# A change to a kernel

A Trainium2 kernel in raw Bass. Each change is traced through the code before it is run; then its result is given, and at the end why.

## The inputs

The reference program's inputs, by name, type and shape:

~~~text
x: float32 [32, 256, 256]
ctx_1024: float32 [32, 256, 256]
itok_BxS2_4_31999: int32 [32, 256]
ctxb_2048x64: float32 [32, 256, 64]
L0_xattn_A: float32 [64, 64]
L0_xattn_Bmat: float32 [256, 64]
L0_xattn_Cmat: float32 [64, 256]
L0_xattn_W_in: float32 [256, 256]
L0_xattn_b_in: float32 [256]
L0_xattn_W_qkv: float32 [768, 256]
L0_xattn_b_qkv: float32 [768]
L0_xattn_W_o: float32 [256, 256]
L0_xattn_b_o: float32 [256]
L0_xattn_W_prog: float32 [256, 64]
L0_xattn_b_prog: float32 [256]
L0_xattn_g1: float32 [256]
L0_xattn_beta1: float32 [256]
L0_xattn_g2: float32 [256]
L0_xattn_beta2: float32 [256]
~~~

## The kernel

This version passes the check below. Parts that the changes do not touch are left out, as marked.

~~~python
from contextlib import ExitStack
import concourse.bass as bass
from concourse import mybir
F32 = mybir.dt.float32
F32R = mybir.dt.float32r
ALU = mybir.AluOpType
ACT = mybir.ActivationFunctionType
AX = mybir.AxisListType
P = 128
EPS = 1e-5
def xattn_seq_kernel(nc, x, ctx_in, itok, probs, A, Bmat, Cmat, W_in, b_in, W_qkv, b_qkv, W_o, b_o,
                     W_prog, b_prog, g1, beta1, g2, beta2, out):
    B, T, H = x.shape
    S = A.shape[0]
    PR = probs.shape[2]
    HD = 32
    NH = H // HD
    NG = H // P
    NJ = P // HD
    NC = T // P
    SCALE = float(HD) ** -0.5
    TQ = P // B
    BS = 16
    TO = T // 4
    GB = 4
    NK = TO // BS
    assert 2 * S == P and NK * 2 * GB == B and NK % 2 == 0
    stack = ExitStack()
    with stack:
        def sb(name, shape, dt=F32):
            return stack.enter_context(nc.sbuf_tensor(name, shape, dt))
        def sem(name):
            return stack.enter_context(nc.semaphore(name))
        def sem2(name):
            return [sem(f"{name}{i}") for i in range(2)]
        ident = sb("ident", [P, P])
        sel_head = sb("sel_head", [P, NH], F32R)
        ones_hd = sb("ones_hd", [P, HD])
        minus_half = sb("minus_half", [P, 4])
        count_start = sb("count_start", [1, 5])
        wT = sb("wT", [P, NG, 3 * H])
        woT = sb("woT", [P, NG, H])
        wu_raw = sb("wu_raw", [P, NG, S])
        wu = sb("wu", [P, NG, S])
# ... lines 45 to 50 left out
        bqk = sb("bqk", [P, 4])
# ... lines 52 to 63 left out
        rstd1 = sb("rstd1", [P, 2, 4])
        xn = sb("xn", [P, 2, NC, H])
        cn = sb("cn", [P, 2, NC, H])
        xnT = sb("xnT", [P, NG, T])
        cnT = sb("cnT", [P, NG, T])
        qk32 = sb("qk32", [P, 2, NG, T])
        qk_hi = sb("qk_hi", [P, 2, NG, T], F32R)
        qk_lo = sb("qk_lo", [P, 2, NG, T], F32R)
        q_stack = [sb(f"q_stack{i}", [P, NJ, NG, T], F32R) for i in range(2)]
        k_stack = [sb(f"k_stack{i}", [P, NJ, NG, T], F32R) for i in range(2)]
        v_sb = sb("v_sb", [P, 2, NC, H])
        neg_max = sb("neg_max", [P, NC, NH])
        neg_maxT = sb("neg_maxT", [P, T], F32R)
        probs_exp = [sb(f"probs_exp{i}", [P, NC, NH, T]) for i in range(1)]
        rsum = sb("rsum", [P, NG, T])
        oT = rsum
        x1 = sb("x1", [P, NC, H])
        stat2 = sb("stat2", [P, 2, 6])
        mv2 = sb("mv2", [P, 2, 2])
        nmean2 = sb("nmean2", [P, 2])
        rstd2 = sb("rstd2", [P, 2])
        xn2 = sb("xn2", [P, NC, H])
        xn2T = sb("xn2T", [P, NG, T])
        mod_b = sb("mod_b", [P, 2, H])
        resid = sb("resid", [P, B, NC, H])
        spare = iter(range(3, B))
        def in_resid(rows, a, width):
            return resid[0:rows, next(spare)].rearrange("p c h -> p (c h)")[:, 0:a * width]\
                .rearrange("p (a w) -> p a w", a=a)
# ... lines 93 to 105 left out
        unit = [stack.enter_context(nc.psum_tensor(f"unit{i}", [P, NJ, T], F32)) for i in range(2)]
        bank = [stack.enter_context(nc.psum_tensor(f"bank{i}", [P, 2, T], F32)) for i in range(4)]
        bank_x, bank_c, bank_o, bank_sum = bank
        mod_dram = nc.dram_tensor("mod_scratch", [B, H], F32).ap()
# ... lines 110 to 112 left out
        consts_pool = sem("consts_pool")
        consts_dve = sem("consts_dve")
# ... lines 115 to 124 left out
        cT_done = sem("cT_done")
        q_psum = sem("q_psum")
        k_psum = sem("k_psum")
        v_psum = sem("v_psum")
        q_done = sem("q_done")
        k_done = sem("k_done")
        v_done = sem("v_done")
        q_split = sem("q_split")
        k_split = sem("k_split")
        stack_in = sem2("stack_in")
        score_psum = sem("score_psum")
        max_done = sem("max_done")
        maxT_psum = sem("maxT_psum")
        maxT_done = sem("maxT_done")
        logit_psum = sem("logit_psum")
        exp_done = sem("exp_done")
        pv_psum = sem("pv_psum")
        rsum_done = sem("rsum_done")
        oT_done = sem("oT_done")
        y_psum = sem("y_psum")
        x1_done = sem("x1_done")
        stats2_done = sem("stats2_done")
        norm2_done = sem("norm2_done")
        resid_done = sem("resid_done")
        x2T_psum = sem("x2T_psum")
        x2T_done = sem("x2T_done")
        u_psum = sem("u_psum")
        u_done = sem("u_done")
# ... lines 153 to 166 left out
        def wait(eng, s, value):
            if isinstance(value, int) and value <= 0:
                return
            eng.wait_ge(s, value)
        def wait_apart(eng, s, value):
            if isinstance(value, int) and value <= 0:
                return
            eng.wait_ge(s, value)
            if not isinstance(value, int):
                eng.nop(nofuse=True)
        def slots(eng, one_slot):
            for s in range(-4, 3):
                one_slot(s, s // 2, s % 2)
            with eng.Fori(1, B // 2 - 3) as i:
                one_slot(2 * i + 1, i, 1)
                one_slot(2 * i + 2, i + 1, 0)
            for s in range(B - 5, B + 1):
                one_slot(s, s // 2, s % 2)
        def has(s, lead):
            return not isinstance(s, int) or 0 <= s + lead < B
        block = stack.enter_context(nc.Block())
        @block.sync
        def _(sp):
# ... lines 190 to 207 left out
            def load_xc(b, parity):
                wait_apart(sp, norm1_done, b - 1)
                wait_apart(sp, resid_pre, b - 1)
                sp.dma_start(x_in[:, parity], x[b].rearrange("(c p) h -> p c h", p=P)
                             if isinstance(b, int) else
                             x[bass.ds(b, 1)].rearrange("a (c p) h -> p (a c) h", p=P)).then_inc(xc_in[parity], 16)
                sp.dma_start(c_in[:, parity], ctx_in[b].rearrange("(c p) h -> p c h", p=P)
                             if isinstance(b, int) else
                             ctx_in[bass.ds(b, 1)].rearrange("a (c p) h -> p (a c) h", p=P)).then_inc(xc_in[parity], 16)
            sp.dma_start(prob_in, probs.rearrange("b (k t) s -> (b k) (t s)", k=TQ)).then_inc(probs_in, 16)
            for dst, src in loads:
                sp.dma_start(dst, src, allow_slow_non_contiguous=True).then_inc(weights_in, 16)
            def one_slot(s, pair, parity):
                other = 1 - parity
                if has(s, 4):
                    load_xc(s + 4, parity)
                if isinstance(s, int) and s == 0:
                    sp.wait_ge(set_e, 12)
                    sp.dma_start(mod_dram, mod_rows[:]).then_inc(mod_out, 16)
                    sp.wait_ge(mod_out, 16)
                if has(s, -1):
                    wait_apart(sp, resid_done, s - 2)
                    sp.dma_start(mod_b[:, other, :],
                                 (mod_dram[s - 1:s] if isinstance(s, int) else mod_dram[bass.ds(s - 1, 1)])
                                 .broadcast_to([P, H])).then_inc(mod_in[other], 16)
                if has(s, 1):
                    wait_apart(sp, logit_psum, 4 * s)
                    for n, (ready, dst) in enumerate(((q_split, q_stack), (k_split, k_stack))):
                        wait_apart(sp, ready, s + 2)
                        for r in range(4):
                            lo = (r % 2) if n == 0 else (r // 2)
                            src = (qk_lo if lo else qk_hi)[:, n].bitcast(F32).rearrange("p g t -> p (g t)")
                            sp.dma_start(dst[other][HD * r:HD * r + HD].bitcast(F32)
                                         .rearrange("p j g t -> p j (g t)"), src).then_inc(stack_in[other], 16)
            slots(sp, one_slot)
            for c in range(T // TO):
                with sp.Fori(0, NK) as k:
                    for g in range(2):
                        wait_apart(sp, out_done[g], NK * c + k + 2)
                        sp.dma_start(out[bass.ds(2 * GB * k + GB * g, GB), TO * c:TO * c + TO].rearrange("b t h -> t b h"),
                                     out_tile[g][TO * (c % 2):TO * (c % 2) + TO]).then_inc(stored[g], 16)
            for g in range(2):
                sp.wait_ge(stored[g], 16 * (B // (2 * GB) * (T // TO) + 1))
        @block.gpsimd
        def _(pool):
            pool.memset(ident[:], 0.0).then_inc(consts_pool, 1)
            pool.memset(sel_batch[:], 1.0 / T).then_inc(consts_pool, 1)
            pool.wait_ge(consts_pool, 2)
            pool.affine_select(out=ident[:], in_=ident[:], compare_op=ALU.not_equal, fill=1.0, base=0,
                               pattern=[[-1, P]], channel_multiplier=1).then_inc(consts_pool, 1)
            pool.affine_select(out=sel_batch[:], in_=sel_batch[:], compare_op=ALU.is_ge, fill=0.0, base=0,
                               pattern=[[-TQ, B]], channel_multiplier=1).then_inc(consts_pool, 1)
            pool.wait_ge(consts_pool, 4)
            pool.affine_select(out=sel_batch[:], in_=sel_batch[:], compare_op=ALU.is_ge, fill=0.0, base=TQ - 1,
                               pattern=[[TQ, B]], channel_multiplier=-1).then_inc(consts_pool, 1)
            pool.wait_ge(consts_pool, 5)
            pool.wait_ge(consts_dve, 2)
            pool.wait_ge(set_e, 13)
            def one_slot(s, pair, parity):
                other = 1 - parity
                if has(s, 1):
                    if has(s, 0):
                        wait(pool, stack_in[parity], 128 * (pair + 1))
                    for n, (ready, split) in enumerate(((q_done, q_split), (k_done, k_split))):
                        wait(pool, ready, s + 2)
                        pool.tensor_tensor(qk_lo[:, n], qk32[:, n], qk_hi[:, n].bitcast(F32), ALU.subtract)\
                            .then_inc(split, 1)
                if has(s, 3):
                    wait(pool, stats1_done, s + 4)
                    pool.tensor_tensor(rstd1[:, other], rstd1[:, other], minus_half[:], ALU.pow)\
                        .then_inc(pool_pow1, 1)
                    wait(pool, pool_pow1, s + 4)
                    wait(pool, xT_psum, s + 2)
                    wait_apart(pool, cT_psum, s + 2)
                    for n, (src, dst) in enumerate(((x_in, xn), (c_in, cn))):
                        for c in range(NC):
                            m = 2 * n + c
                            last = pool.tensor_scalar(dst[:, other, c], src[:, other, c],
                                                      nmean1[:, other, m:m + 1], rstd1[:, other, m:m + 1],
                                                      ALU.add, ALU.mult)
                    last.then_inc(norm1_done, 1)
                    for c in range(NC):
                        dst = resid[:, s + 3, c] if isinstance(s, int) else resid[:, bass.ds(s + 3, 1), c]
                        a = x_in[:, other, c]
                        bb = bo[:]
                        if not isinstance(s, int):
                            a = a.unsqueeze(1)
                            bb = bb.unsqueeze(1)
                        last = pool.tensor_tensor(dst, a, bb, ALU.add)
                    last.then_inc(resid_pre, 1)
                if has(s, -1):
                    wait(pool, stats2_done, s)
                    pool.tensor_tensor(rstd2[:], rstd2[:], minus_half[:, 0:2], ALU.pow).then_inc(pool_pow2, 1)
                    wait(pool, pool_pow2, s)
                    wait_apart(pool, x2T_psum, s - 1)
                    for c in range(NC):
                        last = pool.tensor_scalar(xn2[:, c], x1[:, c], nmean2[:, c:c + 1], rstd2[:, c:c + 1],
                                                  ALU.add, ALU.mult)
                    last.then_inc(norm2_done, 1)
                if has(s, -1):
                    wait(pool, mod_in[other], 16 * (pair + parity))
                    for c in range(NC):
                        dst = resid[:, s - 1, c] if isinstance(s, int) else resid[:, bass.ds(s - 1, 1), c]
                        a, bb = x1[:, c], mod_b[:, other]
                        if not isinstance(s, int):
                            a, bb = a.unsqueeze(1), bb.unsqueeze(1)
                        last = pool.tensor_tensor(dst, a, bb, ALU.add)
                    last.then_inc(resid_done, 1)
            slots(pool, one_slot)
            def load_u(k, h):
                wait_apart(pool, z_ready, BS * (k - 1) + 1)
                pool.tensor_copy(ring[S:P, BS * h:BS * h + BS, :], yu[S:P, bass.ds(BS * k, BS), :]).then_inc(u_loaded, 1)
            pool.wait_ge(resid_done, B)
            pool.wait_ge(cT_psum, B)
            pool.wait_ge(u_done, B)
            load_u(0, 0)
            load_u(1, 1)
            with pool.Fori(1, T // (2 * BS)) as i:
                for h in range(2):
                    load_u(2 * i + h, h)
        @block.scalar
        def _(act):
            act.wait_ge(set_e, 13)
            def copy_v(s, pair, parity):
                if has(s, 1):
                    wait(act, v_psum, s + 2)
                    wait(act, pv_psum, s)
                    act.activation(v_sb[:, 1 - parity], bank_c[:], ACT.Identity).then_inc(v_done, 1)
            def one_slot(s, pair, parity):
                other = 1 - parity
                if has(s, 1):
                    wait(act, xT_psum, s + 2)
                    wait(act, q_psum, s + 1)
                    act.activation(xnT[:], bank_x[:], ACT.Identity).then_inc(xT_done, 1)
                    wait(act, cT_psum, s + 2)
                    wait(act, v_psum, s + 1)
                    act.activation(cnT[:], bank_c[:], ACT.Identity).then_inc(cT_done, 1)
                    for n, (ready, split, done, bnk) in enumerate(((q_psum, q_split, q_done, bank_x),
                                                                   (k_psum, k_split, k_done, bank_c))):
                        wait(act, ready, s + 2)
                        wait(act, split, s + 1)
                        if has(s, 0):
                            wait(act, stack_in[parity], 128 * (pair + 1))
                        for dst in (qk32, qk_hi):
                            for g in range(NG):
                                last = act.activation(dst[:, n, g], bnk[:, g], ACT.Identity,
                                                      bias=bqk[:, 2 * n + g:2 * n + g + 1])
                        last.then_inc(done, 1)
                if has(s, 0):
                    for n in range(4):
                        g, c = divmod(n, 2)
                        wait(act, logit_psum, 4 * s + n + 1)
                        if n == 0:
                            wait(act, pv_psum, s)
                        act.activation(probs_exp[0][:, c, NJ * g:NJ * g + NJ], unit[n % 2][:], ACT.Exp,
                                       scale=SCALE).then_inc(exp_done, 1)
                        if n == 0:
                            copy_v(s, pair, parity)
                else:
                    copy_v(s, pair, parity)
                if has(s, -1):
                    wait(act, x2T_psum, s)
                    wait(act, u_psum, s - 1)
                    act.activation(xn2T[:], bank_x[:], ACT.Identity).then_inc(x2T_done, 1)
                    wait(act, u_psum, s)
                    dst = yu[S:P, :, s - 1:s] if isinstance(s, int) else yu[S:P, :, bass.ds(s - 1, 1)]
                    act.activation(dst, bank_c[S:P, 0, :].unsqueeze(2), ACT.Identity,
                                   bias=bu[S:P, :]).then_inc(u_done, 1)
            slots(act, one_slot)
            act.wait_ge(x2T_done, B)
            act.wait_ge(u_psum, B)
            act.activation(xn2T[0:1, 0, 0:1], xn2T[0:1, 0, 0:1], ACT.Silu)
            with act.Fori(0, T // (2 * BS)) as i:
                for h in range(2):
                    act.wait_ge(ring_free, 2 * i + h + 1)
                    for j in range(BS):
                        act.wait_ge(z_ready, 2 * BS * i + BS * h + j + 1)
                        act.activation(ring[0:S, BS * h + j, :], bank[j % 2][0:S, 0, 0:B], ACT.Silu)\
                            .then_inc(y_ready, 1)
        @block.vector
        def _(dve):
            dve.memset(ones_hd[:], 1.0).then_inc(consts_dve, 1)
            dve.memset(minus_half[:], -0.5)
            dve.memset(rsum[:], 0.0).then_inc(consts_dve, 1)
            for g in range(2):
                dve.memset(count_start[:, 2 * g:2 * g + 1], 0.0).then_inc(out_done[g], 1)
                dve.memset(count_start[:, 2 * g + 1:2 * g + 2], 0.0).then_inc(stored[g], 16)
            dve.memset(count_start[:, 4:5], 0.0).then_inc(ring_free, 2)
            dve.wait_ge(consts_dve, 2)
            dve.tensor_copy(neg_maxT[:], rsum[:, 0]).then_inc(consts_dve, 1)
            dve.wait_ge(consts_pool, 3)
            dve.tensor_copy(sel_head[:], ident[:, 0:NH]).then_inc(consts_dve, 1)
            dve.wait_ge(probs_in, 16)
            dve.tensor_reduce(prob_part[:], prob_in.rearrange("p (t s) -> p s t", s=PR), AX.X, ALU.add)\
                .then_inc(consts_dve, 1)
            dve.wait_ge(weights_in, 16 * 21)
            for r in range(6):
                dve.wait_ge(set_t, r // 2 + 1)
                src = (unit[0], unit[1], bank_x)[r // 2]
                flat = (src[:].rearrange("p a b -> p (a b)"))[:, 256 * (r % 2):256 * (r % 2) + 256]
                flat = flat.rearrange("p (k c) -> p k c", k=NG)
                dst = wT[:, :, P * r:P * r + P]
                if r < 4:
                    for k in range(NG):
# ... lines 412 to 426 left out
            dve.wait_ge(set_t, 6)
            dve.tensor_tensor(bqk[:], bank_x[:, 0, 0:4], bqk_perm[:], ALU.add).then_inc(set_e, 1)
            dve.tensor_tensor(bv[:], bank_x[:, 0, 4:6], bv_nat[:], ALU.add).then_inc(set_e, 1)
            dve.tensor_copy(bu[S:P, :], bank_x[S:P, 0, 8:9]).then_inc(set_e, 1)
            dve.wait_ge(set_t, 7)
            dve.tensor_tensor(mod_rows[:], bank_o[0:B, 0, :], bprog_row[:, 0], ALU.add).then_inc(set_e, 1)
            dve.wait_ge(set_t, 8)
            dve.tensor_tensor(bo[:], bank_c[:, 0], bo_row[:, 0], ALU.add).then_inc(set_e, 1)
            for k in range(NG):
                dve.tensor_scalar(wT[:, k], wT[:, k], vecs[:, 0, k:k + 1], None, ALU.mult)
                ins = dve.tensor_scalar(wu[:, k], wu_raw[:, k], vecs[:, 2, k:k + 1], None, ALU.mult)
            ins.then_inc(set_e, 1)
            def one_slot(s, pair, parity):
                other = 1 - parity
                if has(s, 0):
                    for n in range(4):
                        g, c = divmod(n, 2)
                        wait(dve, score_psum, 4 * s + n + 1)
                        if n == 0:
                            wait(dve, maxT_psum, s)
                        dve.tensor_reduce(neg_max[:, c, NJ * g:NJ * g + NJ], unit[n % 2][:], AX.X, ALU.max,
                                          negate=True).then_inc(max_done, 1)
                    wait(dve, maxT_psum, s + 1)
                    wait(dve, logit_psum, 4 * s)
                    dve.tensor_copy(neg_maxT[0:NH, :], unit[1][0:NH, 0, :]).then_inc(maxT_done, 1)
                if has(s, -1):
                    wait(dve, pv_psum, s)
                    wait(dve, y_psum, s - 1)
                    dve.reciprocal(rsum[:], bank_sum[:]).then_inc(rsum_done, 1)
                    wait(dve, rsum_done, s)
                    dve.tensor_tensor(oT[:], bank_o[:], rsum[:], ALU.mult).then_inc(oT_done, 1)
                if has(s, 4):
                    wait(dve, xc_in[parity], 32 * (pair + 3))
                    wait(dve, stats1_done, s + 4)
                    wait(dve, norm1_done, s + 3)
                    for n, src in enumerate((x_in, c_in)):
                        for c in range(NC):
                            last = dve.bn_stats(stat1[:, 2 * n + c], src[:, parity, c])
                    last.then_inc(dve_stat1, 1)
                    wait_apart(dve, dve_stat1, s + 5)
                    for m in range(4):
                        last = dve.bn_aggr(mv1[:, parity, m], stat1[:, m])
                    last.then_inc(dve_mv1, 1)
                    wait(dve, dve_mv1, s + 5)
                    dve.tensor_scalar(nmean1[:, parity], mv1[:, parity, :, 0], -1.0, None, ALU.mult)
                    dve.tensor_scalar(rstd1[:, parity], mv1[:, parity, :, 1], EPS, None, ALU.add)\
                        .then_inc(stats1_done, 1)
                if has(s, -1):
                    wait(dve, y_psum, s)
                    wait(dve, resid_done, s - 1)
                    wait(dve, norm2_done, s - 1)
                    wait(dve, resid_pre, s)
                    if isinstance(s, int):
                        dve.tensor_tensor(x1[:], bank_x[:], resid[:, s - 1], ALU.add).then_inc(x1_done, 1)
                    else:
                        dve.tensor_tensor(x1[:].unsqueeze(1), bank_x[:].unsqueeze(1), resid[:, bass.ds(s - 1, 1)], ALU.add)\
                            .then_inc(x1_done, 1)
                    wait(dve, x1_done, s)
                    for c in range(NC):
                        last = dve.bn_stats(stat2[:, c], x1[:, c])
                    last.then_inc(dve_stat2, 1)
                    wait_apart(dve, dve_stat2, s)
                    for c in range(NC):
                        last = dve.bn_aggr(mv2[:, c], stat2[:, c])
                    last.then_inc(dve_mv2, 1)
                    wait(dve, norm2_done, s - 1)
                    wait_apart(dve, dve_mv2, s)
                    dve.tensor_scalar(nmean2[:], mv2[:, :, 0], -1.0, None, ALU.mult)
                    dve.tensor_scalar(rstd2[:], mv2[:, :, 1], EPS, None, ALU.add).then_inc(stats2_done, 1)
            slots(dve, one_slot)
            def write_back(k, h):
                wait(dve, y_ready, BS * k + BS + 1)
                dve.tensor_copy(yu[0:S, bass.ds(BS * k, BS), :], ring[0:S, BS * h:BS * h + BS, :]).then_inc(ring_free, 1)
            def outputs(c, k):
                q = NK * c + k
                dve.wait_ge(ring_free, NK * (c + 1) + 2)
                dve.tensor_copy(yu_stage, yu[:, TO * c:TO * c + TO, bass.ds(2 * GB * k, 2 * GB)]
                                .rearrange("p t b -> p b t")).then_inc(stage_done, 1)
                rows = slice(TO * (c % 2), TO * (c % 2) + TO)
                for g in range(2):
                    wait_apart(dve, stored[g], 16 * q + 16)
                    wait_apart(dve, out_psum, 2 * q + g + 1)
                    dve.tensor_tensor(out_tile[g][rows], unit[g][rows],
                                      resid[rows, bass.ds(2 * GB * k + GB * g, GB), c // 2], ALU.add)\
                        .then_inc(out_done[g], 1)
# ... lines 512 to 527 left out
        def _(pe):
            pe.wait_ge(consts_pool, 3)
            pe.wait_ge(weights_in, 16 * 21)
            for r in range(6):
# ... lines 532 to 544 left out
            for k in range(NG):
                for m in range(NG):
                    pe.matmul(bank_sum[:, 0, S * k:S * k + S], win_nat[:, m, P * k:P * k + P], bmat[:, m],
                              start=(m == 0), stop=(m == NG - 1))
            pe.wait_ge(consts_dve, 5)
            pe.wait_ge(consts_pool, 5)
            pe.matmul(bank_sum[0:PR, 1, 0:B], prob_part[:], sel_batch[:], start=True, stop=True).then_inc(set_t, 1)
            pe.wait_ge(set_e, 8)
            for r in range(6):
# ... lines 554 to 560 left out
            last.then_inc(set_t, 1)
            pe.matmul(bank_o[0:B, 0, :], prob_meanT[:], wprogT[:], start=True, stop=True).then_inc(set_t, 1)
            pe.wait_ge(set_e, 10)
            for k in range(NG):
# ... lines 565 to 567 left out
            pe.wait_ge(set_e, 14)
            pe.wait_ge(consts_dve, 4)
            def transposes(src, other, dst):
                for c in range(NC):
                    for k in range(NG):
                        last = pe.transpose(dst[:, k, P * c:P * c + P], src[:, other, c, P * k:P * k + P], ident[:])
                return last
            def project(n, bnk, src):
                for g in range(NG):
                    for k in range(NG):
                        last = pe.matmul(bnk[:, g], wT[:, k, H * n + P * g:H * n + P * g + P], src[:, k],
                                         start=(k == 0), stop=(k == NG - 1))
                return last
            def one_slot(s, pair, parity):
                other = 1 - parity
                def scores(b, parity, n):
                    g, c = divmod(n, 2)
                    if n < 2:
                        wait(pe, exp_done, 4 * b - 1 + n)
                    else:
                        wait(pe, max_done, 4 * b + n - 1)
                    for j in range(NJ):
                        last = pe.matmul(unit[n % 2][:, j], q_stack[parity][:, j, g, P * c:P * c + P],
                                         k_stack[parity][:, j, g], start=True, stop=True)
                    last.then_inc(score_psum, 1)
                def logits(n):
                    g, c = divmod(n, 2)
                    if n == 1:
                        wait(pe, maxT_done, s + 1)
                    elif n > 1:
                        wait(pe, exp_done, 4 * s + n - 1)
                    for j in range(NJ):
                        pe.matmul(unit[n % 2][:, j], k_stack[parity][:, j, g, P * c:P * c + P],
                                  q_stack[parity][:, j, g], start=True, stop=False)
                        if n == 0 and j == 0:
                            wait(pe, maxT_done, s + 1)
                        last = pe.matmul(unit[n % 2][:, j], sel_head[:, NJ * g + j:NJ * g + j + 1].broadcast_to([P, P]),
                                         neg_maxT[:],
                                         start=False, stop=True)
                    last.then_inc(logit_psum, 1)
                def values(n):
                    g, c = divmod(n, 2)
                    wait(pe, exp_done, 4 * s + n + 1)
                    if n == 0:
                        wait(pe, v_done, s + 1)
                        wait(pe, oT_done, s)
                    for bnk in (bank_o, bank_sum):
                        for j in range(NJ):
                            h = NJ * g + j
                            w = v_sb[:, parity, c, HD * h:HD * h + HD] if bnk is bank_o else ones_hd[:]
                            last = pe.matmul(bnk[HD * j:HD * j + HD, g], w, probs_exp[0][:, c, h],
                                             start=(c == 0), stop=(c == NC - 1), tile_position=(0, HD * j))
                    if n == 3:
                        last.then_inc(pv_psum, 1)
                if has(s, 1):
                    wait(pe, norm1_done, s + 2)
                    wait(pe, q_done, s + 1)
                    wait(pe, x2T_done, s - 1)
                    transposes(xn, other, bank_x).then_inc(xT_psum, 1)
                    wait(pe, v_done, s + 1)
                    wait(pe, u_done, s - 1)
                    transposes(cn, other, bank_c).then_inc(cT_psum, 1)
                    wait(pe, xT_done, s + 2)
                    project(0, bank_x, xnT).then_inc(q_psum, 1)
                if has(s, 0):
                    scores(s, parity, 2)
                if has(s, 1):
                    wait(pe, cT_done, s + 2)
                    project(1, bank_c, cnT).then_inc(k_psum, 1)
                if has(s, 0):
                    scores(s, parity, 3)
                    wait(pe, max_done, 4 * s + 4)
                    for c in range(NC):
                        last = pe.transpose(unit[1][0:NH, 0, P * c:P * c + P], neg_max[:, c], ident[:])
                    last.then_inc(maxT_psum, 1)
                    logits(0)
                if has(s, 1):
                    wait(pe, k_done, s + 2)
                    for c in range(NC):
                        for k in range(NG):
                            last = pe.matmul(bank_c[:, c], cnT[:, k, P * c:P * c + P], wT[:, k, 2 * H:3 * H],
                                             start=(k == 0), stop=(k == NG - 1))
                    last.then_inc(v_psum, 1)
                if has(s, 0):
                    logits(1)
                if has(s, -1):
                    wait(pe, oT_done, s)
                    if has(s, 1):
                        wait(pe, q_done, s + 2)
                    else:
                        wait(pe, x2T_done, s - 1)
                    for c in range(NC):
                        for g in range(NG):
                            last = pe.matmul(bank_x[:, c], oT[:, g, P * c:P * c + P], woT[:, g],
                                             start=(g == 0), stop=(g == NG - 1))
                    last.then_inc(y_psum, 1)
                if has(s, 0):
                    values(0)
                    logits(2)
                    values(1)
                    logits(3)
                    values(2)
                    values(3)
                if has(s, -1):
                    wait(pe, norm2_done, s)
                    wait(pe, x1_done, s)
                    for c in range(NC):
                        for k in range(NG):
                            last = pe.transpose(bank_x[:, k, P * c:P * c + P], xn2[:, c, P * k:P * k + P], ident[:])
                    last.then_inc(x2T_psum, 1)
                if has(s, 1):
                    wait(pe, stack_in[other], 128 * (pair + parity + 1))
                    scores(s + 1, other, 0)
                    scores(s + 1, other, 1)
                if has(s, -1):
                    wait(pe, x2T_done, s)
                    if has(s, 1):
                        wait(pe, v_done, s + 2)
                    else:
                        wait(pe, u_done, s - 1)
                    for k in range(NG):
                        last = pe.matmul(bank_c[S:P, 0, :], wu[:, k], xn2T[:, k], start=(k == 0), stop=(k == NG - 1))
                    last.then_inc(u_psum, 1)
            slots(pe, one_slot)
            def output(c, k, n):
                q, g = NK * c + k, n // GB
                if n == 0:
                    pe.wait_ge(stage_done, q + 1)
                if n % GB == 0:
                    pe.wait_ge(out_done[g], q + 1)
                prod = pe.matmul(unit[g][TO * (c % 2):TO * (c % 2) + TO, n % GB], yu_stage[:, n], c2[:],
                                 start=True, stop=True)
                if n % GB == GB - 1:
                    prod.then_inc(out_psum, 1)
            for c in range(T // TO):
                with pe.Fori(0, NK // 2) as i:
                    for h in range(2):
                        k = 2 * i + h
                        pe.wait_ge(u_loaded, NK * c + k + 1)
                        for j in range(BS):
                            pe.wait_ge(y_ready, TO * c + BS * k + j + 1)
                            pe.matmul(bank[j % 2][0:S, 0, 0:B], aT2[:], ring[:, (BS * h + j - 1) % (2 * BS), :],
                                      start=True, stop=True).then_inc(z_ready, 1)
                            if c > 0 and j >= BS - 2 * GB:
                                output(c - 1, k, j - (BS - 2 * GB))
# ... lines 713 to 715 left out
_INS = ["x", "ctx_1024", "itok_BxS2_4_31999", "ctxb_2048x64", "L0_xattn_A", "L0_xattn_Bmat", "L0_xattn_Cmat",
        "L0_xattn_W_in", "L0_xattn_b_in", "L0_xattn_W_qkv", "L0_xattn_b_qkv", "L0_xattn_W_o", "L0_xattn_b_o",
        "L0_xattn_W_prog", "L0_xattn_b_prog", "L0_xattn_g1", "L0_xattn_beta1", "L0_xattn_g2", "L0_xattn_beta2"]
def kernel(**inputs):
# ... lines 720 to 725 left out
    for name in _INS:
        a = np.ascontiguousarray(inputs[name])
        arrays[f"in_{name}"] = a
        args.append(nc.dram_tensor(f"in_{name}", a.shape, mb.dt.from_np(a.dtype), kind="ExternalInput").ap())
    out = nc.dram_tensor("out_0", inputs["x"].shape, mb.dt.float32, kind="ExternalOutput").ap()
# ... lines 731 to 734 left out
~~~

## The check

Each version is built for the chip and then run in the instruction-level simulator with its race detector on. The run must end, and the outputs must be finite and agree with the reference within bounds. A version can fail by a data race, a semaphore race, a deadlock, NaN or inf, wrong values, a read of memory that it has not written, or a refusal by the build. The simulator fills memory that was never written with NaN and refuses most reads of bytes that still belong to an earlier tile.

## Change 1, to the kernel above

~~~diff
--- before.py
+++ after.py
@@ -18,6 +18,8 @@
     NG = H // P
     NJ = P // HD
     NC = T // P
+    STACK = 7 * 16
+    MR = 3 * HD
     SCALE = float(HD) ** -0.5
     TQ = P // B
     BS = 16
@@ -34,7 +36,7 @@
         def sem2(name):
             return [sem(f"{name}{i}") for i in range(2)]
         ident = sb("ident", [P, P])
-        sel_head = sb("sel_head", [P, NH], F32R)
+        zeros = sb("zeros", [NH, P])
         ones_hd = sb("ones_hd", [P, HD])
         minus_half = sb("minus_half", [P, 4])
         count_start = sb("count_start", [1, 5])
@@ -72,8 +74,7 @@
         q_stack = [sb(f"q_stack{i}", [P, NJ, NG, T], F32R) for i in range(2)]
         k_stack = [sb(f"k_stack{i}", [P, NJ, NG, T], F32R) for i in range(2)]
         v_sb = sb("v_sb", [P, 2, NC, H])
-        neg_max = sb("neg_max", [P, NC, NH])
-        neg_maxT = sb("neg_maxT", [P, T], F32R)
+        neg_max = sb("neg_max", [P, NC, MR + NH])
         probs_exp = [sb(f"probs_exp{i}", [P, NC, NH, T]) for i in range(1)]
         rsum = sb("rsum", [P, NG, T])
         oT = rsum
@@ -135,7 +136,8 @@
         score_psum = sem("score_psum")
         max_done = sem("max_done")
         maxT_psum = sem("maxT_psum")
-        maxT_done = sem("maxT_done")
+        maxT0_done = sem("maxT0_done")
+        maxT1_done = sem("maxT1_done")
         logit_psum = sem("logit_psum")
         exp_done = sem("exp_done")
         pv_psum = sem("pv_psum")
@@ -232,10 +234,13 @@
                                  .broadcast_to([P, H])).then_inc(mod_in[other], 16)
                 if has(s, 1):
                     wait_apart(sp, logit_psum, 4 * s)
+                    sp.dma_start(q_stack[other][MR:MR + NH].bitcast(F32).rearrange("p j g (n w) -> p (j g n) w", w=P),
+                                 zeros[:].unsqueeze(1).broadcast_to([NH, NJ * NG * T // P, P]))\
+                        .then_inc(stack_in[other], 16)
                     for n, (ready, dst) in enumerate(((q_split, q_stack), (k_split, k_stack))):
                         wait_apart(sp, ready, s + 2)
-                        for r in range(4):
-                            lo = (r % 2) if n == 0 else (r // 2)
+                        for r in range(3):
+                            lo = r == (1 if n == 0 else 2)
                             src = (qk_lo if lo else qk_hi)[:, n].bitcast(F32).rearrange("p g t -> p (g t)")
                             sp.dma_start(dst[other][HD * r:HD * r + HD].bitcast(F32)
                                          .rearrange("p j g t -> p j (g t)"), src).then_inc(stack_in[other], 16)
@@ -261,13 +266,20 @@
             pool.affine_select(out=sel_batch[:], in_=sel_batch[:], compare_op=ALU.is_ge, fill=0.0, base=TQ - 1,
                                pattern=[[TQ, B]], channel_multiplier=-1).then_inc(consts_pool, 1)
             pool.wait_ge(consts_pool, 5)
+            pool.memset(neg_max[:], 0.0).then_inc(consts_pool, 1)
+            pool.memset(zeros[:], 0.0).then_inc(consts_pool, 1)
+            pool.wait_ge(consts_pool, 7)
+            for n in range(2):
+                pool.tensor_copy(k_stack[n][MR:P], ident[MR:P, MR:MR + NH].rearrange("p (g j) -> p j g", j=NJ)
+                                 .unsqueeze(3).broadcast_to([P - MR, NJ, NG, T])).then_inc(consts_pool, 1)
+            pool.wait_ge(consts_pool, 9)
             pool.wait_ge(consts_dve, 2)
             pool.wait_ge(set_e, 13)
             def one_slot(s, pair, parity):
                 other = 1 - parity
                 if has(s, 1):
                     if has(s, 0):
-                        wait(pool, stack_in[parity], 128 * (pair + 1))
+                        wait(pool, stack_in[parity], STACK * (pair + 1))
                     for n, (ready, split) in enumerate(((q_done, q_split), (k_done, k_split))):
                         wait(pool, ready, s + 2)
                         pool.tensor_tensor(qk_lo[:, n], qk32[:, n], qk_hi[:, n].bitcast(F32), ALU.subtract)\
@@ -328,11 +340,16 @@
         @block.scalar
         def _(act):
             act.wait_ge(set_e, 13)
-            def copy_v(s, pair, parity):
-                if has(s, 1):
-                    wait(act, v_psum, s + 2)
-                    wait(act, pv_psum, s)
-                    act.activation(v_sb[:, 1 - parity], bank_c[:], ACT.Identity).then_inc(v_done, 1)
+            def split_in(s, pair, parity, n, ready, split, done):
+                wait(act, ready, s + 2)
+                wait(act, split, s + 1)
+                if has(s, 0):
+                    wait(act, stack_in[parity], STACK * (pair + 1))
+                for dst in (qk32, qk_hi):
+                    for g in range(NG):
+                        last = act.activation(dst[:, n, g], bank_x[:, g], ACT.Identity,
+                                              bias=bqk[:, 2 * n + g:2 * n + g + 1])
+                last.then_inc(done, 1)
             def one_slot(s, pair, parity):
                 other = 1 - parity
                 if has(s, 1):
@@ -340,19 +357,19 @@
                     wait(act, q_psum, s + 1)
                     act.activation(xnT[:], bank_x[:], ACT.Identity).then_inc(xT_done, 1)
                     wait(act, cT_psum, s + 2)
+                    wait(act, k_psum, s + 1)
                     wait(act, v_psum, s + 1)
                     act.activation(cnT[:], bank_c[:], ACT.Identity).then_inc(cT_done, 1)
-                    for n, (ready, split, done, bnk) in enumerate(((q_psum, q_split, q_done, bank_x),
-                                                                   (k_psum, k_split, k_done, bank_c))):
-                        wait(act, ready, s + 2)
-                        wait(act, split, s + 1)
-                        if has(s, 0):
-                            wait(act, stack_in[parity], 128 * (pair + 1))
-                        for dst in (qk32, qk_hi):
-                            for g in range(NG):
-                                last = act.activation(dst[:, n, g], bnk[:, g], ACT.Identity,
-                                                      bias=bqk[:, 2 * n + g:2 * n + g + 1])
-                        last.then_inc(done, 1)
+                    split_in(s, pair, parity, 0, q_psum, q_split, q_done)
+                    wait(act, v_psum, s + 2)
+                    wait(act, pv_psum, s)
+                    act.activation(v_sb[:, 1 - parity], bank_c[:], ACT.Identity).then_inc(v_done, 1)
+                if has(s, 0):
+                    wait(act, maxT_psum, s + 1)
+                    act.activation(q_stack[parity][MR:MR + NH, :, 1], unit[1][MR:MR + NH, 0:1, :]
+                                   .broadcast_to([NH, NJ, T]), ACT.Identity).then_inc(maxT1_done, 1)
+                if has(s, 1):
+                    split_in(s, pair, parity, 1, k_psum, k_split, k_done)
                 if has(s, 0):
                     for n in range(4):
                         g, c = divmod(n, 2)
@@ -361,10 +378,6 @@
                             wait(act, pv_psum, s)
                         act.activation(probs_exp[0][:, c, NJ * g:NJ * g + NJ], unit[n % 2][:], ACT.Exp,
                                        scale=SCALE).then_inc(exp_done, 1)
-                        if n == 0:
-                            copy_v(s, pair, parity)
-                else:
-                    copy_v(s, pair, parity)
                 if has(s, -1):
                     wait(act, x2T_psum, s)
                     wait(act, u_psum, s - 1)
@@ -394,9 +407,10 @@
                 dve.memset(count_start[:, 2 * g + 1:2 * g + 2], 0.0).then_inc(stored[g], 16)
             dve.memset(count_start[:, 4:5], 0.0).then_inc(ring_free, 2)
             dve.wait_ge(consts_dve, 2)
-            dve.tensor_copy(neg_maxT[:], rsum[:, 0]).then_inc(consts_dve, 1)
-            dve.wait_ge(consts_pool, 3)
-            dve.tensor_copy(sel_head[:], ident[:, 0:NH]).then_inc(consts_dve, 1)
+            for n in range(2):
+                dve.tensor_copy(q_stack[n][MR:P].rearrange("p j g t -> p j (g t)"),
+                                rsum[MR:P].rearrange("p g t -> p (g t)").unsqueeze(1)
+                                .broadcast_to([P - MR, NJ, NG * T])).then_inc(consts_dve, 1)
             dve.wait_ge(probs_in, 16)
             dve.tensor_reduce(prob_part[:], prob_in.rearrange("p (t s) -> p s t", s=PR), AX.X, ALU.add)\
                 .then_inc(consts_dve, 1)
@@ -444,11 +458,11 @@
                         wait(dve, score_psum, 4 * s + n + 1)
                         if n == 0:
                             wait(dve, maxT_psum, s)
-                        dve.tensor_reduce(neg_max[:, c, NJ * g:NJ * g + NJ], unit[n % 2][:], AX.X, ALU.max,
+                        dve.tensor_reduce(neg_max[:, c, MR + NJ * g:MR + NJ * g + NJ], unit[n % 2][:], AX.X, ALU.max,
                                           negate=True).then_inc(max_done, 1)
                     wait(dve, maxT_psum, s + 1)
-                    wait(dve, logit_psum, 4 * s)
-                    dve.tensor_copy(neg_maxT[0:NH, :], unit[1][0:NH, 0, :]).then_inc(maxT_done, 1)
+                    dve.tensor_copy(q_stack[parity][MR:MR + NH, :, 0], unit[1][MR:MR + NH, 0:1, :]
+                                    .broadcast_to([NH, NJ, T])).then_inc(maxT0_done, 1)
                 if has(s, -1):
                     wait(dve, pv_psum, s)
                     wait(dve, y_psum, s - 1)
@@ -477,9 +491,9 @@
                     wait(dve, norm2_done, s - 1)
                     wait(dve, resid_pre, s)
                     if isinstance(s, int):
-                        dve.tensor_tensor(x1[:], bank_x[:], resid[:, s - 1], ALU.add).then_inc(x1_done, 1)
+                        dve.tensor_tensor(x1[:], bank_c[:], resid[:, s - 1], ALU.add).then_inc(x1_done, 1)
                     else:
-                        dve.tensor_tensor(x1[:].unsqueeze(1), bank_x[:].unsqueeze(1), resid[:, bass.ds(s - 1, 1)], ALU.add)\
+                        dve.tensor_tensor(x1[:].unsqueeze(1), bank_c[:].unsqueeze(1), resid[:, bass.ds(s - 1, 1)], ALU.add)\
                             .then_inc(x1_done, 1)
                     wait(dve, x1_done, s)
                     for c in range(NC):
@@ -592,18 +606,15 @@
                     last.then_inc(score_psum, 1)
                 def logits(n):
                     g, c = divmod(n, 2)
-                    if n == 1:
-                        wait(pe, maxT_done, s + 1)
-                    elif n > 1:
+                    if n == 0:
+                        wait(pe, maxT0_done, s + 1)
+                    elif n == 1:
+                        wait(pe, maxT1_done, s + 1)
+                    else:
                         wait(pe, exp_done, 4 * s + n - 1)
                     for j in range(NJ):
-                        pe.matmul(unit[n % 2][:, j], k_stack[parity][:, j, g, P * c:P * c + P],
-                                  q_stack[parity][:, j, g], start=True, stop=False)
-                        if n == 0 and j == 0:
-                            wait(pe, maxT_done, s + 1)
-                        last = pe.matmul(unit[n % 2][:, j], sel_head[:, NJ * g + j:NJ * g + j + 1].broadcast_to([P, P]),
-                                         neg_maxT[:],
-                                         start=False, stop=True)
+                        last = pe.matmul(unit[n % 2][:, j], k_stack[parity][:, j, g, P * c:P * c + P],
+                                         q_stack[parity][:, j, g], start=True, stop=True)
                     last.then_inc(logit_psum, 1)
                 def values(n):
                     g, c = divmod(n, 2)
@@ -621,44 +632,46 @@
                         last.then_inc(pv_psum, 1)
                 if has(s, 1):
                     wait(pe, norm1_done, s + 2)
-                    wait(pe, q_done, s + 1)
+                    wait(pe, k_done, s + 1)
                     wait(pe, x2T_done, s - 1)
                     transposes(xn, other, bank_x).then_inc(xT_psum, 1)
                     wait(pe, v_done, s + 1)
                     wait(pe, u_done, s - 1)
                     transposes(cn, other, bank_c).then_inc(cT_psum, 1)
+                if has(s, 0):
+                    scores(s, parity, 2)
+                if has(s, 1):
                     wait(pe, xT_done, s + 2)
                     project(0, bank_x, xnT).then_inc(q_psum, 1)
                 if has(s, 0):
-                    scores(s, parity, 2)
+                    scores(s, parity, 3)
                 if has(s, 1):
                     wait(pe, cT_done, s + 2)
-                    project(1, bank_c, cnT).then_inc(k_psum, 1)
-                if has(s, 0):
-                    scores(s, parity, 3)
-                    wait(pe, max_done, 4 * s + 4)
-                    for c in range(NC):
-                        last = pe.transpose(unit[1][0:NH, 0, P * c:P * c + P], neg_max[:, c], ident[:])
-                    last.then_inc(maxT_psum, 1)
-                    logits(0)
-                if has(s, 1):
-                    wait(pe, k_done, s + 2)
                     for c in range(NC):
                         for k in range(NG):
                             last = pe.matmul(bank_c[:, c], cnT[:, k, P * c:P * c + P], wT[:, k, 2 * H:3 * H],
                                              start=(k == 0), stop=(k == NG - 1))
                     last.then_inc(v_psum, 1)
                 if has(s, 0):
+                    wait(pe, max_done, 4 * s + 4)
+                    for c in range(NC):
+                        last = pe.transpose(unit[1][0:MR + NH, 0, P * c:P * c + P], neg_max[:, c], ident[:])
+                    last.then_inc(maxT_psum, 1)
+                if has(s, 1):
+                    wait(pe, q_done, s + 2)
+                    project(1, bank_x, cnT).then_inc(k_psum, 1)
+                if has(s, 0):
+                    logits(0)
                     logits(1)
                 if has(s, -1):
                     wait(pe, oT_done, s)
                     if has(s, 1):
-                        wait(pe, q_done, s + 2)
+                        wait(pe, v_done, s + 2)
                     else:
-                        wait(pe, x2T_done, s - 1)
+                        wait(pe, u_done, s - 1)
                     for c in range(NC):
                         for g in range(NG):
-                            last = pe.matmul(bank_x[:, c], oT[:, g, P * c:P * c + P], woT[:, g],
+                            last = pe.matmul(bank_c[:, c], oT[:, g, P * c:P * c + P], woT[:, g],
                                              start=(g == 0), stop=(g == NG - 1))
                     last.then_inc(y_psum, 1)
                 if has(s, 0):
@@ -670,21 +683,21 @@
                     values(3)
                 if has(s, -1):
                     wait(pe, norm2_done, s)
-                    wait(pe, x1_done, s)
+                    if has(s, 1):
+                        wait(pe, k_done, s + 2)
+                    else:
+                        wait(pe, x2T_done, s - 1)
                     for c in range(NC):
                         for k in range(NG):
                             last = pe.transpose(bank_x[:, k, P * c:P * c + P], xn2[:, c, P * k:P * k + P], ident[:])
                     last.then_inc(x2T_psum, 1)
                 if has(s, 1):
-                    wait(pe, stack_in[other], 128 * (pair + parity + 1))
+                    wait(pe, stack_in[other], STACK * (pair + parity + 1))
                     scores(s + 1, other, 0)
                     scores(s + 1, other, 1)
                 if has(s, -1):
                     wait(pe, x2T_done, s)
-                    if has(s, 1):
-                        wait(pe, v_done, s + 2)
-                    else:
-                        wait(pe, u_done, s - 1)
+                    wait(pe, x1_done, s)
                     for k in range(NG):
                         last = pe.matmul(bank_c[S:P, 0, :], wu[:, k], xn2T[:, k], start=(k == 0), stop=(k == NG - 1))
                     last.then_inc(u_psum, 1)
~~~

### Trace

1. Hunks in order.
- Constants STACK=112 and MR=96.
- `sel_head` and `neg_maxT` removed; `zeros [NH,P]` added; `neg_max` widened to 104 columns.
- `maxT_done` becomes `maxT0_done` and `maxT1_done`.
- SP: a zero DMA into `q_stack[other][96:104]`, then three row blocks each for q and k.
- Pool: memsets of `neg_max` and `zeros`, selector copies into `k_stack[n][96:128]`, `consts_pool` up to 9.
- ACT: `split_in` reads `bank_x` for q and k; v copy moved earlier; ACT writes the g=1 maxima.
- DVE: zero fill of `q_stack[n][96:128]`; maxima in columns 96..103; g=0 maxima into `q_stack`; x1 reads `bank_c`.
- PE: logits in one matmul each; k projected into `bank_x`, y into `bank_c`; the 104-row transpose; new waits and order.

2. Sizes. The layout gives H=T=256, so NH=8, NG=2, NJ=4, NC=2. The zero DMA destination is 8 x (4·2·2) x 128 and its source is `broadcast_to([NH, NJ * NG * T // P, P])` = 8 x 16 x 128. They match. Increments per load are 1+3+3=7, times 16 = 112 = STACK. SBUF per partition changes by +768 (`neg_max`) +512 (`zeros`) -1024 -32 = +224 bytes. The total cannot be formed from the printed lines.

3. Arithmetic. q blocks are hi, lo, hi; k blocks are hi, hi, lo. The product is hi·hi + lo·hi + hi·lo, and only lo·lo is lost, which is a second-order term. Row 96+h of `k_stack` at (j,g) is `ident[96+h, 96+4g+j]`, which is 1 only for h=4g+j. `q_stack` row 96+h holds the negative maximum of head h, so each logit gains exactly its own head's maximum. Rows 104..127 are zero in both. Scores need zero in rows 96..103 of q; the zero DMA supplies that before scores. Rounding of the maximum is the same along a softmax row, so it cancels.

4. First writers. Does anything read `zeros` too early? SP first issues the zero DMA at s=-1. Before it, `load_xc(3)` waits `norm1_done` 2, which Pool raises only after `pool.wait_ge(consts_pool, 9)`. That closes `zeros`, `neg_max` and the selectors. The DVE fill of `q_stack` raises `consts_dve` to 4 and prob_part to 5; PE waits 5 before its later `set_t`, and Pool waits `set_e` 13 behind that. The total of 5 is unchanged, so `pe.wait_ge(consts_dve, 5)` still fires. `rsum` is zeroed under the wait for 2. The dropped DVE wait on `consts_pool` 3 guarded the removed read of `ident`; some setup lines of DVE and PE are left out.

5. Reuse of `q_stack`. Take s=6, parity 0. The zero DMA for batch 7 goes to `q_stack[1]` after `logit_psum` 24, that is, all logits of batches 0..5. Batch 5 was the last user of buffer 1. For batch 6, DVE and ACT write rows 96..103 of `q_stack[0]` after `maxT_psum` 7, which PE raises after `max_done` 28, hence after all four score groups. `logits(0)` waits `maxT0_done` 7, `logits(1)` waits `maxT1_done` 7. Groups 0 and 1 use g=0, written by DVE; groups 2 and 3 use g=1, written by ACT and waited for at group 1. Both waits also protect `unit[1]` from being overwritten while it is read.

6. Could the early zero DMA upset a wait on `stack_in`? In slot 7 it adds to `stack_in[0]` for batch 8, while Pool and ACT in slot 6 waited on `stack_in[0]` >= 112·4. SP passed `q_split` 8 in slot 6, and Pool raises that after its wait. ACT's second wait precedes its exps of slot 6, and `logit_psum` 28 needs exps of that slot. PE saw 448 before scores of batch 6. All earlier waits are settled before the new increment; no semaphore race follows.

7. `bank_x` in slot s: xn transposes wait `k_done` s+1 and `x2T_done` s-1; q projection waits `xT_done` s+2; k projection waits `q_done` s+2; xn2 transposes wait `k_done` s+2, or in the last slots `x2T_done` s-1. Each prior reader is covered.

8. `bank_c`: cn transposes wait `v_done` s+1 and `u_done` s-1; v waits `cT_done` s+2; y waits `v_done` s+2, or `u_done` s-1 when no v exists; u waits `x1_done` s. For s=B, y waits `u_done` B-1, the previous slot's count. `cnT` now has two readers, v then k, and ACT waits both `k_psum` s+1 and `v_psum` s+1 before rewriting it. Closed.

9. Deadlock. ACT in a middle slot: xnT, cnT, q split, v, maxT1, k split, exps, x2T, u. PE supplies in order xT, cT, scores 2, q, scores 3, v, maxT, k, logits 0 and 1, y, values. DVE maxima need scores and the previous slot's `maxT_psum` s; `maxT0` follows. The k projection needs `q_done`, already raised by ACT. The y matmul needs `oT_done` s, which rests on `pv_psum` s from the previous slot. `stack_in[other]` needs `k_split` s+2, which Pool gives from `k_done` before its later waits. At s=-1 q, v and k run and no maxima are awaited; at s=B-1 none of the projections. No cycle.

10. Operands. The transpose writes `unit[1][0:104, 0, 128c..]`, at most 104 partitions and within one 2 KiB bank. Columns 0..95 of `neg_max` are zero from Pool. DVE and ACT read PSUM from partition 96 and write SBUF partition 96, both legal; Pool's new operands are all in SBUF. Step 0 appears only on sources.

11. Both DVE (`tensor_copy(q_stack[parity][MR:MR + NH, :, 0]`) and ACT (`:, 1`) are released by the same `maxT_psum` and read `unit[1][MR:MR + NH, 0:1, :]`. That is the same bank and the same quadrant with nothing between them. The Trainium skill's PSUM page says two engines in one bank and quadrant collide on silicon, reads against reads included. As a data race in memory terms there is none: both only read, their destinations are disjoint in g, and PE's next write to the bank waits for both. Whether the simulator counts a read beside a read as a bank conflict is not shown by the code.

12. Also checked: `neg_max` is rewritten by DVE only after `maxT_psum` s; `v_sb` is rewritten after `pv_psum` s; the removed DVE wait on `logit_psum` guarded `neg_maxT`, now replaced by step 5's chain.

13. Weighing. Values, counts, bank reuse and order close. The riskiest new access is the paired read of `unit[1]`, a real hazard on the chip; for memory contents it is closed by PE's waits on `maxT0_done` and `maxT1_done`. The forecast is a pass, with a bank conflict as the main alternative.

Verdict before the run: it passes the check (chance of passing: 66 in 100).

### Result

The version failed with a data race.

~~~text
PsumBankConflict: PSUM bank conflict (core 0): Activation READ(unit1) and the earlier DVE READ(unit1) both use PSUM bank 2, partitions 96-127, and nothing orders them: the earlier instruction is DVE instruction #81 and engine Activation is only synchronized with DVE instructions through #80.
Prior Instruction I-1519 : DVE TensorCopy wait:S[maxT_psum]>=1 out=[dt.float32r@q_stack0_set+196608:[[2048, 8], [512, 4], [1, 256]]] in=[dt.float32@unit1_set+98304:[[1024, 8], [0, 4], [1, 256]]]  update:S[maxT0_done]++1
Current Instruction I-840 : ACT Activation wait:S[maxT_psum]>=1 out=[dt.float32r@q_stack0_set+196864:[[2048, 8], [512, 4], [1, 256]]] in=[dt.float32@unit1_set+98304:[[1024, 8], [0, 4], [1, 256]], 0, 1, 0] func=ActivationFunctionType.Identity  update:S[maxT1_done]++1
~~~

## Trying a fix

Step 11 found it: I-1519 (DVE) and I-840 (Activation), both released by `maxT_psum` 1, read `unit1`, bank 2, partitions 96-127. A repair can order the pair; making ACT wait for `maxT0_done` does so, since `logits(0)` needs DVE's half first.

~~~diff
--- before.py
+++ after.py
@@ -367,4 +367,5 @@
                 if has(s, 0):
                     wait(act, maxT_psum, s + 1)
+                    wait(act, maxT0_done, s + 1)
                     act.activation(q_stack[parity][MR:MR + NH, :, 1], unit[1][MR:MR + NH, 0:1, :]
                                    .broadcast_to([NH, NJ, T]), ACT.Identity).then_inc(maxT1_done, 1)
~~~

`maxT0_done` s+1 comes from DVE's copy of the same slot, so ACT's read follows it. That copy needs only `maxT_psum`, never ACT's `maxT1_done`, so no cycle appears. The next increment follows scores that wait on ACT's exps, so the new wait is free of a semaphore race. Other sharing of `bank_c` between ACT and DVE is separated by PE. The fault showed at batch 0, so later batches and final values remain the risk; a pass is likely. Chance of passing: 85 in 100.

The patched version passed the check.

The pass confirms that ACT's read of `unit[1]` after DVE's satisfies the check through the last batch; the patched version was not run on a chip. The wait cures the fault and gives up the overlap of the two copies. "never ACT's `maxT1_done`" holds within one slot only: DVE's copy in a later slot rests, through PE's `logits(1)`, on the earlier slot's count. ACT's own wait on `maxT_psum` is now implied and could go.

## Why change 1 failed

The deciding rule is on the Trainium skill's PSUM page: two engines may not use one bank and quadrant at once, whatever the bytes. Before the change a single DVE copy moved the transposed maxima into `neg_maxT`, and ACT reached the unit only after PE's logits, so no pair of readers stood open. A chip is exposed too: by that page, overlapping reads raise `PSUM_COLLISION` and mostly return wrong data. That this pair overlaps in time on a chip was not run.

The trace in hindsight. Step 11 found the exact pair and stated the skill page's rule. It then weighed the pair as memory traffic, because "both only read", and left the simulator's treatment as "not shown by the code". The page it cites counts read against read, so disjoint destinations could not close the matter.

Step 13 is wrong to count bank reuse among the things that close: PE's waits on `maxT0_done` and `maxT1_done` protect the contents from a later PE write and leave ACT and DVE unordered. The code shows this before any run: neither engine waited for the other's done semaphore before its read, and the patched version adds just that wait on ACT's side.

Step 10 checked that each engine's operand was legal alone and took no account of the two together. The recounts of 112 increments per load, +224 bytes and the semaphore values in steps 2, 4, 5 and 6 hold.

To carry over. When a change leaves PSUM accesses of two different engines (PE, ACT or DVE) with nothing that orders them, compare their banks and 32-partition quadrants. If both are the same, the pair needs an order, or one access must move to another bank or quadrant, even when both only read.
